# A change to a kernel

A Trainium2 kernel in Tile. Each change is traced through the code before it is run; then its result is given, and at the end why.

## The inputs

The reference program's inputs, by name, type and shape:

~~~text
x: float32 [64, 1024, 14, 14]
L0_conv_w1: float32 [256, 1024, 1, 1]
L0_conv_b1: float32 [256]
L0_conv_g1: float32 [256]
L0_conv_be1: float32 [256]
L0_conv_w2: float32 [256, 256, 3, 3]
L0_conv_b2: float32 [256]
L0_conv_g2: float32 [256]
L0_conv_be2: float32 [256]
L0_conv_w3: float32 [1024, 256, 1, 1]
L0_conv_b3: float32 [1024]
L0_conv_g3: float32 [1024]
L0_conv_be3: float32 [1024]
L0_conv_residual_scale: float32 [1]
L1_conv_w1: float32 [256, 1024, 1, 1]
L1_conv_b1: float32 [256]
L1_conv_g1: float32 [256]
L1_conv_be1: float32 [256]
L1_conv_w2: float32 [256, 256, 3, 3]
L1_conv_b2: float32 [256]
L1_conv_g2: float32 [256]
L1_conv_be2: float32 [256]
L1_conv_w3: float32 [1024, 256, 1, 1]
L1_conv_b3: float32 [1024]
L1_conv_g3: float32 [1024]
L1_conv_be3: float32 [1024]
L1_conv_residual_scale: float32 [1]
~~~

## The kernel

This version passes the check below. Parts that the changes do not touch are left out, as marked.

~~~python
import itertools
from contextlib import ExitStack
from functools import partial
import concourse.bass as bass
import concourse.tile as tile
from concourse import masks, mybir
from concourse._compat import with_exitstack
FP = mybir.dt.float32
AF = mybir.ActivationFunctionType
ALU = mybir.AluOpType
P = 128
N, C, H, W = 64, 1024, 14, 14
HW = H * W
M = 256
CS = C // P
MS = M // P
G = 2
T = N // G
PX = G * HW
WH = W // 2
EPS = 1e-5
NPX = N * HW
CH = 2
NZT = 6
FIRST, LAST = 12, 1
RUN = 3 * P
STEP = 4 * RUN
STEPS = (NPX - (FIRST + LAST) * CH * P) // STEP
LAG = 14
GI = 8
NG = N // GI
GPX = GI * HW
RT, NF = 4, 6
LINE = GI * W
BUFS = dict(ua=3, ub=3, t=2, r=4, sums=3, diffs=4, v=3, ls=3, f=2)
PARTS = 5
FOUR = 0, 2, 3, 4, 5
NKS = [4 if i in FOUR else 5 for i in range(NF)]
NK = max(NKS)
D1D2, D0, D3, D1, D2 = range(5)
SUM, DIFF, D0M2, D3M1 = range(4)
ODD, EVEN = range(2)
COLUMNS = "odd", "even"
B1, G1, BE1, B2, G2, BE2 = (MS * i for i in range(6))
B3, G3, BE3 = (6 * MS + CS * i for i in range(3))
RS = 6 * MS + 3 * CS
NPAR = RS + 1
@with_exitstack
def bottlenecks(ctx: ExitStack, tc: tile.TileContext, x, w1s, w2s, w3s, pars, out):
    nc = tc.nc
    keep = ctx.enter_context(tc.tile_pool(name="keep", bufs=1))
    small = ctx.enter_context(tc.tile_pool(name="small", bufs=2))
    dram = ctx.enter_context(tc.tile_pool(name="dram", bufs=1, space=bass.MemoryType.DRAM))
    y_all = keep.tile([P, MS, NPX], FP, tag="y", name="y")
    y_grp = y_all.rearrange("p s (g h l) -> p s g h l", g=NG, h=H)
    mids = [dram.tile([P, CS * PX], FP, tag=f"mid{t}", name=f"mid{t}") for t in range(T)]
    us = [
        [dram.tile([P, MS, MS, NKS[i], P], FP, tag=f"u{b}_{i}", name=f"u{b}_{i}") for i in range(NF)]
        for b in range(2)
    ]
    def two(t, s):
        j = t % (GI // G)
        return y_grp[:, s, t // (GI // G), :, j * G * W : (j + 1) * G * W]
    class Psum:
        def __init__(self, scope, cycle, **bufs):
            self.pool = scope.enter_context(tc.tile_pool(name="psum", bufs=1, space=bass.MemoryType.PSUM))
            self.cycle, self.bufs = itertools.cycle(cycle), bufs
        def tile(self, n=PX, tag=None):
            tag = tag or next(self.cycle)
            return self.pool.tile([P, 512], FP, tag=tag, name=tag, bufs=self.bufs.get(tag, 1))[:, :n]
    def load_x(pool, b, t, parts=1):
        xt = pool.tile([P, CS, PX], FP, tag="x", name=f"x_{b}_{t}")
        n = CS // parts
        for i in range(parts):
            nc.sync.dma_start(
                out=xt[:, i * n : (i + 1) * n, :].rearrange("p s f -> p (s f)"),
                in_=(x[t] if b == 0 else mids[t])[:, i * n * PX : (i + 1) * n * PX],
            )
        return xt
    def load_w1(pool, b, queue):
        w = pool.tile([P, MS, 2, CS // 2, P], FP, tag="w1", name=f"w1_{b}")
        for h in range(2):
            for o in range(MS):
                queue.dma_start(out=w[:, o, h], in_=w1s[b][:, o, h])
        return w
    def sums_tile(pool, n):
        return pool.tile([P, n, 4 * CS // 2 * P], FP, tag="ws", name="ws")
    def combine(a, s):
        s = s.rearrange("p (i s m) -> p i s m", i=4, m=P)
        s = [s[:, i] for i in range(4)]
        tc.keep_in_program_order(nc.vector.tensor_add(s[0], a[1][0], a[1][1]))
        nc.vector.tensor_sub(s[1], s[0], a[0][0])
        tc.keep_in_program_order(nc.vector.tensor_sub(s[2], a[0][0], a[1][0]))
        nc.vector.tensor_sub(s[3], a[0][1], s[1])
        return a, s
    def combine_w1(w, s):
        return combine([[w[:, o, h] for h in range(2)] for o in range(MS)], s)
    def combine_w3(w, s):
        n = CS // 2
        return combine([[w[:, k, o * n : (o + 1) * n] for k in range(MS)] for o in range(2)], s)
    def load_w3(pool, b):
        w = pool.tile([P, MS, CS, P], FP, tag="w3", name=f"w3_{b}")
        nc.sync.dma_start(out=w, in_=w3s[b])
        return w
    def matmul(*args, **kw):
        tc.keep_in_program_order(nc.tensor.matmul(*args, **kw))
    def filters(eng, b, s, o, spare, pinned=False):
        first, second = spare
        w, n = 3 * P, NK * P
        g = first[:, : 3 * w].rearrange("p (r m) -> p r m", r=3)
        even, quad = first[:, 3 * w : 4 * w], first[:, 4 * w : 5 * w]
        rest, twice = first[:, 5 * w + n :], second[:, 4 * n : 4 * n + w]
        nc.sync.dma_start(out=g, in_=w2s[b][:, s, o])
        yield
        def scaled(to, v, by):
            eng.tensor_scalar(to, v, by, None, ALU.mult)
        ins = eng.tensor_tensor(even, g[:, 0], g[:, 2], ALU.add)
        if pinned:
            tc.keep_in_program_order(ins)
        scaled(quad, g[:, 2], 4.0)
        eng.tensor_tensor(quad, quad, g[:, 0], ALU.add)
        scaled(twice, g[:, 1], 2.0)
        parts = {
            0: (g[:, 0], None, None, 1.0 / 4),
            1: (even, g[:, 1], ALU.add, -1.0 / 6),
            2: (even, g[:, 1], ALU.subtract, -1.0 / 6),
            3: (quad, twice, ALU.add, 1.0 / 24),
            4: (quad, twice, ALU.subtract, 1.0 / 24),
            5: (g[:, 2], None, None, 1.0),
        }
        for i, (row, more, op, by) in parts.items():
            u = second[:, (i - 1) * n :] if more is not None else first[:, 3 * w :][:, (2 * w if i == 0 else 0) :]
            u = u[:, : NKS[i] * P].rearrange("p (k m) -> p k m", k=NKS[i])
            if more is not None:
                v = rest[:, :w]
                eng.tensor_tensor(v, row, more, op)
                row = v
            if i in FOUR:
                r0, r1, r2 = (row[:, k * P : (k + 1) * P] for k in range(3))
                ends = rest[:, w : w + P]
                eng.tensor_tensor(ends, r0, r2, ALU.add)
                eng.tensor_tensor(u[:, SUM], ends, r1, ALU.add)
                eng.tensor_tensor(u[:, DIFF], ends, r1, ALU.subtract)
                scaled(u[:, SUM : DIFF + 1], u[:, SUM : DIFF + 1], 0.5 * by)
                scaled(u[:, D0M2], r0, -by)
                scaled(u[:, D3M1], r2, by)
            else:
                row = row.rearrange("p (k m) -> p k m", k=3)
                scaled(u[:, D0 : D3 + 1], row[:, 0::2], by)
                scaled(u[:, D1D2], row[:, 1], by)
                eng.tensor_tensor(
                    u[:, D1 : D2 + 1], u[:, D0 : D3 + 1], u[:, D1D2 : D1D2 + 1].to_broadcast([P, 2, P]), ALU.subtract
                )
            nc.gpsimd.dma_start(out=us[b][i][:, s, o], in_=u)
            yield
    class Seven:
        def bank(self, tag):
            return self.psum.tile(self.n, self.prefix + tag)
        def p1(self):
            self.y = self.bank("y")
            yield from self.product(self.y, self.a[0][0], self.b[0][0], True)
            self.after1()
        def p2(self):
            self.x = self.bank("x")
            yield from self.product(self.x, self.a[0][1], self.b[1][0], True)
            self.after2()
        def p3(self):
            yield from self.product(self.p, self.s[3], self.b[1][1], False)
            self.after3()
        def p4(self):
            yield from self.product(self.y, self.a[1][1], self.t4, False)
            self.after4()
        def p5(self):
            self.p = self.bank("p")
            yield from self.product(self.p, self.s[0], self.t1, True)
            self.after5()
        def p6(self):
            yield from self.product(self.y, self.s[1], self.t2, False)
            self.after6()
        def p7(self):
            yield from self.product(self.y, self.s[2], self.t3, False)
            self.after7()
        def last(self):
            yield from self.p3()
            yield from self.p4()
    def stream(items):
        before = None
        for now in items:
            yield from now.p1()
            if before is not None:
                yield from before.last()
            yield from now.p6()
            if before is not None:
                before.end()
            yield from now.p2()
            yield from now.p5()
            yield from now.p7()
            before = now
        yield from before.last()
        before.end()
    def act(*args, **kw):
        tc.keep_in_program_order(nc.scalar.activation(*args, **kw))
    class Conv1(Seven):
        prefix = "a"
        def __init__(self, psum, pool, xs, ts, w1, par, stats):
            self.psum, self.pool, self.ts, self.par, self.stats = psum, pool, ts, par, stats
            self.a, self.s = w1
            self.n = n = len(xs) * PX // 2
            px = [slice(0, n)] * 2 if len(xs) == 2 else [slice(0, n), slice(n, 2 * n)]
            self.b = [
                [xt[:, h * CS // 2 : (h + 1) * CS // 2, p] for xt, p in zip((xs[0], xs[-1]), px)] for h in range(2)
            ]
        def sum(self, i):
            return self.pool.tile([P, CS // 2, self.n], FP, tag=f"at{i}", name=f"at{i}")
        def product(self, bank, w, b, start):
            n = CS // 2
            for i in range(n):
                matmul(bank, w[:, i, :], b[:, i, :], start=start and i == 0, stop=i == n - 1, skip_group_check=True)
                yield
        def saved(self, tag):
            v = self.pool.tile([P, self.n], FP, tag=tag, name=tag)
            act(v, self.y, AF.Copy)
            return v
        def last(self):
            yield from self.p4()
            yield from self.p3()
        def end(self):
            if self.ts[-1] == T - 1 - len(self.ts):
                summarize(self.stats, T // 2 - 1, T - len(self.ts), PX)
        def result(self, o, i, bank, more=None):
            bias = self.par[:, B1 + o : B1 + o + 1]
            if len(self.ts) == 2:
                y = whole = two(self.ts[i], o)
            else:
                whole = two(self.ts[0], o)
                y = whole[:, i * H // 2 : (i + 1) * H // 2]
            ps, more = (v and v.rearrange("p (h l) -> p h l", l=G * W) for v in (bank, more))
            if more is None:
                act(y, ps, AF.Identity, bias=bias)
            else:
                nc.vector.scalar_tensor_tensor(y, ps, bias, more, ALU.add, ALU.add)
            if len(self.ts) == 2 or o != i:
                nc.vector.bn_stats(self.stats[:, o, self.ts[i % len(self.ts)], :], whole)
        def after1(self):
            self.u1 = self.saved("au1")
            self.t1, self.t2, self.t3 = (self.sum(i) for i in range(1, 4))
            nc.vector.tensor_sub(self.t3, self.b[1][1], self.b[0][1])
            nc.vector.tensor_add(self.t2, self.t3, self.b[0][0])
            nc.vector.tensor_sub(self.t1, self.b[0][1], self.b[0][0])
        def after2(self):
            self.result(0, 0, self.x, self.u1)
        def after3(self):
            self.result(0, 1, self.p, self.u2)
        def after4(self):
            self.result(1, 0, self.y)
        def after5(self):
            pass
        def after6(self):
            self.u2 = self.saved("au2")
            self.t4 = self.sum(4)
            nc.vector.tensor_sub(self.t4, self.b[1][0], self.t2)
        def after7(self):
            self.result(1, 1, self.p, self.saved("au3"))
    def column_sums(pool, ys, n):
        sums = []
        for i in range(4):
            v = pool.tile([P, n], FP, tag=f"ct{i}", name=f"ct{i}", bufs=2 if i > 1 else 1)
            sums.append(v.rearrange("p (h l) -> p h l", l=G * W))
        t1, t2, t3, t4 = sums
        nc.vector.tensor_sub(t3, ys[1][1], ys[0][1])
        nc.vector.tensor_add(t2, t3, ys[0][0])
        nc.vector.tensor_sub(t1, ys[0][1], ys[0][0])
        nc.vector.tensor_sub(t4, ys[1][0], t2)
        return sums
    class Conv3(Seven):
        prefix = "c"
        def __init__(self, psum, pool, xt, q, n, ys, sums, w3, aff, to):
            self.psum, self.pool, self.xt, self.n = psum, pool, xt, n
            self.o, self.to = (q, q + CS // 2), to
            (a, s), (self.scale, self.shift) = w3, aff
            self.a, self.s = [[w[:, q] for w in row] for row in a], [w[:, q] for w in s]
            self.b, (self.t1, self.t2, self.t3, self.t4) = ys, sums
            self.u12 = pool.tile([P, 2 * n], FP, tag="cu12", name="cu12", bufs=2)
        def product(self, bank, w, b, start):
            matmul(
                bank.rearrange("p (h l) -> p h l", l=G * W), w, b, start=start, stop=True, skip_group_check=True
            )
            yield
        def saved(self, v, row):
            o = self.o[row]
            act(v, self.y, AF.Identity, scale=self.scale[:, o : o + 1])
            return v
        def part(self, row, i):
            return self.xt[:, self.o[row], i * self.n : (i + 1) * self.n]
        def add(self, row, i, bank):
            o, v = self.o[row], self.part(row, i)
            nc.vector.scalar_tensor_tensor(v, bank, self.scale[:, o : o + 1], v, ALU.mult, ALU.add)
        def relu(self, row):
            o = self.o[row]
            v = self.xt[:, o, :]
            act(v, v, AF.Relu, bias=self.shift[:, o : o + 1])
        def after1(self):
            self.saved(self.u12[:, : self.n], 0)
        def after6(self):
            self.saved(self.u12[:, self.n :], 0)
        def after2(self):
            self.add(0, 0, self.x)
        def after5(self):
            self.add(1, 1, self.p)
        def after7(self):
            u3 = self.saved(self.pool.tile([P, self.n], FP, tag="cu3", name="cu3", bufs=2), 1)
            nc.gpsimd.tensor_add(self.part(1, 1), self.part(1, 1), u3)
        def after3(self):
            self.add(0, 1, self.p)
            v = self.xt[:, self.o[0], :]
            nc.gpsimd.tensor_add(v, v, self.u12)
        def after4(self):
            self.add(1, 0, self.y)
        def end(self):
            for row in range(2):
                self.relu(row)
            if self.to is not None:
                nc.scalar.dma_start(out=self.to, in_=self.xt.rearrange("p s f -> p (s f)"))
    class Conv3Pair(Conv3):
        def part(self, row, i):
            return self.xt[i][:, self.o[row], :]
        def after3(self):
            self.add(0, 1, self.p)
            for i in range(2):
                v = self.part(0, i)
                nc.gpsimd.tensor_add(v, v, self.u12[:, i * self.n : (i + 1) * self.n])
        def end(self):
            for i in range(2):
                o, v = self.o[0], self.part(0, i)
                act(v, v, AF.Relu, bias=self.shift[:, o : o + 1])
        def go_out(self):
            for i in range(2):
                o, v = self.o[1], self.part(1, i)
                tc.keep_in_program_order(
                    nc.vector.tensor_scalar(v, v, self.shift[:, o : o + 1], 0.0, ALU.add, ALU.max)
                )
            q, step = self.o[0], CS // 2
            for i in range(2):
                nc.sync.dma_start(
                    out=self.to[i].rearrange("p (s f) -> p s f", s=CS)[:, q::step, :], in_=self.xt[i][:, q::step, :]
                )
    def plain_conv1(psum, t, xt, a, par, stats):
        banks = [psum.tile() for o in range(MS)]
        for h in range(2):
            for o, ps in enumerate(banks):
                for s in range(CS // 2):
                    matmul(ps, a[o][h][:, s], xt[:, h * CS // 2 + s], start=h + s == 0, stop=h + s == CS // 2)
        for o, ps in enumerate(banks):
            y = two(t, o)
            nc.scalar.activation(
                y, ps.rearrange("p (h l) -> p h l", h=H), AF.Identity, bias=par[:, B1 + o : B1 + o + 1]
            )
            nc.vector.bn_stats(stats[:, o, t, :], y)
    def norm(s, y, aff, act=nc.scalar.activation):
        scale, shift = aff
        act(y, y, AF.Relu, bias=shift[:, s : s + 1], scale=scale[:, s : s + 1])
    def norm_vector(s, y, aff):
        scale, shift = aff
        nc.vector.tensor_scalar(y, y, scale[:, s : s + 1], shift[:, s : s + 1], ALU.mult, ALU.add)
        nc.vector.tensor_scalar(y, y, 0.0, None, ALU.max)
    def conv2(psum, pool, b, par, aff, stats):
        order = (1, 2), (3, 4), (NF - 1, 0)
        pairs = [(g, p) for g in range(NG) for p in order]
        each = list(itertools.product(range(MS), range(MS)))
        for tag in COLUMNS * 2:
            n = MS * RT * GI * WH
            matmul(psum.tile(n, tag), ident, ident[:, :1].to_broadcast([P, n]), start=True, stop=True)
        full = RT - 1
        moments = small.tile([P, MS, 2, NG - 2], FP, tag="moments", name="moments")
        center = small.tile([P, MS], FP, tag="center", name="center")
        first_stats = pool.tile([P, MS, PARTS, nc.vector.BN_STATS_DIM], FP, tag="first_stats", name="first_stats")
        idle = pool.tile([P, GPX], FP, tag="idle", name="idle")
        def rows(g, s, k, first, end):
            return y_grp[:, s, g, 4 * first + k - 1 : 4 * end + k - 4 : 4, :]
        def new(tag, tiles=RT):
            v = pool.tile([P, MS * RT * LINE], FP, tag=tag, name=tag, bufs=BUFS.get(tag, 1))
            return v[:, : MS * tiles * LINE].rearrange("p (s r l) -> p s r l", s=MS, r=tiles)
        def last(to, g, k, by, s=slice(0, MS)):
            nc.scalar.activation(to[:, s, RT - 1, :], y_grp[:, s, g, 4 * (RT - 1) + k - 1, :], AF.Copy, scale=by)
        def stt(to, a, by, c):
            nc.vector.scalar_tensor_tensor(to, a, by, c, ALU.mult, ALU.add)
        def combine(g, pair, between=None):
            ra, rb = (new("r", full if pair[0] == 3 else RT) for i in range(2))
            def ready(i, r):
                lines = (full if i in (3, 4) else RT) * GI
                r = r.rearrange("p s r (i w) -> p s (r i) w", i=GI)
                def half(tag):
                    return pool.tile([P, MS, RT * GI, WH], FP, tag=tag, name=tag, bufs=BUFS[tag])[:, :, :lines]
                sums, diffs = half("sums"), None
                nc.vector.tensor_add(sums, r[:, :, :, WH:], r[:, :, :, :WH])
                if i in FOUR:
                    diffs = half("diffs")
                    nc.gpsimd.tensor_sub(diffs, r[:, :, :, :WH], r[:, :, :, WH:])
                    v = pool.tile([P, MS * RT * GI * W], FP, tag="v", name="v", bufs=BUFS["v"])
# ... lines 400 to 409 left out
                for tag, a, e in (("ua", 0, 1), ("ub", 1, NKS[i])):
                    n = MS * MS * (NK - 1 if a else 1) * P
                    v = pool.tile([P, n], FP, tag=tag, name=tag, bufs=BUFS[tag])
# ... lines 413 to 457 left out
        class Products:
            def __init__(self, i, lines, r, sums, diffs, u, first):
                self.i, self.lines, self.n = i, lines, lines * WH
                self.r, self.sums, self.diffs, self.u, self.first = r, sums, diffs, u, first
                self.four = i in FOUR
            def bank(self, tag):
                return psum.tile(MS * self.n, tag).rearrange("p (o n) -> p o n", o=MS)
            def filter(self, s, o, k):
                return self.u[1][:, s, o, k - 1] if k else self.u[0][:, s, o, 0]
            def whole(self, tag, k, v):
                to = self.bank(tag)
                for o, s in each:
                    matmul(
                        to[:, o], self.filter(s, o, k), v[:, s].rearrange("p l c -> p (l c)"),
                        start=(s == 0), stop=(s == MS - 1),
                    )
                return to
            def biased(self, to, m):
                for v in to:
                    if self.i == 1:
                        for o in range(MS):
                            nc.scalar.activation(v[:, o], m[:, o], AF.Identity, bias=par[:, B2 + o : B2 + o + 1])
                    else:
                        nc.scalar.activation(v, m, AF.Copy)
            def later(self, k, v, op):
                l = self.whole("l", k, v)
                ls = pool.tile([P, MS * RT * GI * WH], FP, tag="ls", name="ls", bufs=BUFS["ls"])
                self.ls, self.op = ls[:, : MS * self.n].rearrange("p (o n) -> p o n", o=MS), op
                self.biased([self.ls], l)
            def start(self):
                self.ls = None
                self.banks = {q: self.bank(COLUMNS[q]) for q in (EVEN, ODD)}
                if not self.first:
                    self.biased(self.banks.values(), self.whole("m", 0, self.sums))
            def middle(self):
                if self.four:
                    self.later(DIFF, self.diffs, ALU.subtract)
# ... lines 495 to 516 left out
            def column(self, q, v=None):
                v = self.banks[q] if v is None else v
                return v.rearrange("p o (l c) -> p (o l) c", c=WH)
            def add(self, q, to, v):
                nc.vector.tensor_tensor(to, v, self.column(q, self.ls), ALU.add if q == EVEN else self.op)
        def half(f, q):
            return f.rearrange("p o r (i q c) -> p q (o r i) c", i=GI, q=2)[:, q]
        def outputs(c):
            f = new("f", c.lines // GI)
            for q in c.banks:
                c.add(q, half(f, q), c.column(q))
            return f
        def finish():
# ... lines 530 to 532 left out
                def stat(k, lines):
                    if to is not None:
                        for o in range(MS):
                            nc.vector.bn_stats(to[:, o, k, :], lines[:, o])
# ... lines 537 to 584 left out
            yield
        def entry(half, count, mean, var):
            to = stats[:, :, 0, 3 * half : 3 * half + 3]
            nc.vector.memset(to[:, :, 0], float(count))
            nc.vector.tensor_copy(to[:, :, 1], mean)
            nc.vector.tensor_scalar(to[:, :, 2], var, float(count), None, ALU.mult)
        def begin():
            mv = small.tile([P, MS, nc.vector.BN_AGGR_DIM], FP, tag="mv_first", name="mv_first")
            for o in range(MS):
                nc.vector.bn_aggr(mv[:, o, :], first_stats[:, o].rearrange("p t f -> p (t f)"))
            nc.vector.tensor_scalar(center, mv[:, :, 0], -1.0, None, ALU.mult)
            entry(0, GPX, mv[:, :, 0], mv[:, :, 1])
        def moment(g, o, k):
            act(
                idle, y_all[:, o, g * GPX : (g + 1) * GPX], (AF.Identity, AF.Square)[k], bias=center[:, o : o + 1],
                accum_out=moments[:, o, k, g - 1 : g],
            )
        def merge():
            n = GPX * (NG - 2)
            m = small.tile([P, MS, 2], FP, tag="m12", name="m12")
            for o in range(MS):
                nc.vector.tensor_reduce(m[:, o], moments[:, o], mybir.AxisListType.X, ALU.add)
            nc.vector.tensor_scalar(m, m, 1.0 / n, None, ALU.mult)
            var = small.tile([P, MS], FP, tag="m12var", name="m12var")
            nc.vector.tensor_mul(var, m[:, :, 0], m[:, :, 0])
            nc.vector.tensor_sub(var, m[:, :, 1], var)
            nc.vector.tensor_sub(m[:, :, 0], m[:, :, 0], center)
            entry(1, n, m[:, :, 0], var)
        top = 8
        norm(0, y_grp[:, 0, 0], aff)
        norm_vector(1, y_grp[:, 1, 0, :top], aff)
        def items():
            for g, pair in pairs:
                first = (g, pair) == pairs[0]
                for item in combine(g, pair, partial(norm, 1, y_grp[:, 1, 0, top:], aff) if first else None):
                    yield item
        def long_work(g, k):
            if g + 1 < NG and k in (1, 2):
                norm(k - 1, y_grp[:, k - 1, g + 1], aff, act)
                return
            i = (0, None, None, 1, 2, 3)[k] if g + 1 < NG else k
            if g > 1 and i < 4:
                moment(g - 1, i // 2, i % 2)
# ... lines 628 to 647 left out
    def conv3(psum, t, o, w3):
        ps = psum.tile()
        for s in range(MS):
            matmul(
                ps.rearrange("p (h l) -> p h l", h=H), w3[:, s, o, :], two(t, s), start=(s == 0), stop=(s == MS - 1)
            )
        return ps
    def gram(psum, pool, homes, aff, less, beside):
        g0, g1 = psum.tile(M + 1, "cp"), psum.tile(P + 1, "ap")
        zts = [pool.tile([P, CH, M + 1], FP, tag=f"zt{i}", name=f"zt{i}") for i in range(NZT)]
# ... lines 658 to 667 left out
        def spread(k):
            x = homes[k % 2][:, : MS * STEP].rearrange("p (s j f) -> p s j f", s=MS, j=4)
            for i, j in itertools.product(range(4), range(4)):
                queue = nc.gpsimd if (4 * i + j) % 8 in (2, 5, 7) else nc.sync
                a = start + k * STEP + i * RUN
                queue.dma_start(out=x[32 * i : 32 * i + 32, :, j], in_=y_all[32 * j : 32 * j + 32, :, a : a + RUN])
            return x.rearrange("p s j f -> p (s j) f")
        def by_tensor(a):
            tp = psum.tile(CH * M)
# ... lines 677 to 687 left out
        def by_vector(x, i):
            zt = next(zts)
            tc.keep_in_program_order(
                nc.vector.transpose(
                    zt[:, :, :M].rearrange("p b (n c) -> p b n c", c=32),
                    x[:, :, i * CH * 32 : (i + 1) * CH * 32].rearrange("p n (b r) -> p b n r", r=32),
                )
            )
            return zt
        def pairs():
            for i in range(FIRST):
                yield by_tensor(i * CH * P)
            for k in range(STEPS):
                x = ready.pop(0)
                for i in range(RUN // (CH * 32)):
                    yield by_vector(x, i)
                if k + 2 < STEPS:
                    ready.append(spread(k + 2))
            for i in range(LAST):
                yield by_tensor(NPX - (LAST - i) * CH * P)
        ready = [spread(k) for k in range(2)]
        total = NPX // (CH * P)
        before = None
        for k, zt in enumerate(itertools.chain(pairs(), (None,))):
            if before is not None:
                for c in range(CH):
                    first, last = k == 1 and c == 0, k == total and c == CH - 1
                    matmul(g0, before[:, c, 0:P], before[:, c, :], start=first, stop=last)
                    matmul(g1, before[:, c, P:M], before[:, c, P:], start=first, stop=last)
            before = zt
            if k in beside:
                beside[k]()
        return g0, g1
    def conv3_stats(psum, one, grams, w3, mv):
        g0p, g1p = grams
        g0 = one.tile([P, M + 1], FP, tag="g0", name="g0")
        g1 = one.tile([P, P + 1], FP, tag="g1", name="g1")
        off = one.tile([P, P], FP, tag="goff", name="goff")
        nc.vector.tensor_scalar(g0, g0p, 1.0 / NPX, None, ALU.mult)
        nc.scalar.activation(g1, g1p, AF.Copy, scale=1.0 / NPX)
        nc.vector.tensor_scalar(off, g0[:, P:M], 2.0, None, ALU.mult)
        means = g0[:, M:], g1[:, P:]
        quad = psum.tile(2 * CS, "ax").rearrange("p (o k) -> p o k", k=2)
        ones = one.tile([P, 1], FP, tag="ones", name="ones")
        nc.vector.memset(ones, 1.0)
        half = CS // 2
        q = one.tile([P, MS, C], FP, tag="q", name="q")
        for h in range(2):
            cols = slice(h * half, (h + 1) * half)
            t0, t1 = psum.tile(half * P), psum.tile(half * P)
            matmul(t0, g0[:, 0:P], w3[:, 0, cols, :], start=True, stop=True)
            matmul(t1, off, w3[:, 0, cols, :], start=True, stop=False)
            matmul(t1, g1[:, 0:P], w3[:, 1, cols, :], start=False, stop=True)
            qs = [q[:, s, h * half * P : (h + 1) * half * P] for s in range(MS)]
            for s, t in ((0, t0), (1, t1)):
                nc.vector.tensor_mul(qs[s], t, w3[:, s, cols, :].rearrange("p o c -> p (o c)"))
            nc.vector.tensor_add(qs[0], qs[0], qs[1])
        for o in range(CS):
            for s in range(MS):
                matmul(quad[:, o, 0:1], w3[:, s, o, :], means[s], start=(s == 0), stop=(s == MS - 1))
        for o in range(CS):
            matmul(quad[:, o, 1:2], q[:, 0, o * P : (o + 1) * P], ones, start=True, stop=True)
        nc.vector.tensor_copy(mv, quad)
        sq = small.tile([P, CS], FP, tag="sq", name="sq")
        nc.vector.tensor_mul(sq, mv[:, :, 0], mv[:, :, 0])
        nc.vector.tensor_sub(mv[:, :, 1], mv[:, :, 1], sq)
    def residual(psum, xt, b, t, w3, aff, made=()):
        scale, shift = aff
        to = mids[t] if b == 0 else out[t]
        step = 2 if b == 1 and t == T - 1 else CS
        for o in range(CS):
            ps = made[o] if o < len(made) else conv3(psum, t, o, w3)
            v = xt[:, o, :]
            nc.vector.scalar_tensor_tensor(v, ps, scale[:, o : o + 1], v, ALU.mult, ALU.add)
            nc.scalar.activation(v, v, AF.Relu, bias=shift[:, o : o + 1])
            if (o + 1) % step == 0:
                queue = nc.gpsimd if step == CS else nc.sync
                queue.dma_start(
                    out=to[:, (o + 1 - step) * PX : (o + 1) * PX],
                    in_=xt[:, o + 1 - step : o + 1, :].rearrange("p s f -> p (s f)"),
                )
    def final(psum, pool, xpool, xs, a, w3, aff):
        units = []
        def pairs():
            for t in range(1, T - 1, 2):
                ys = [[two(t + i, s) for i in range(2)] for s in range(MS)]
                sums = column_sums(pool, ys, PX)
                for q in range(CS // 2):
                    units.append(Conv3Pair(psum, pool, xs[t : t + 2], q, PX, ys, sums, w3, aff, out[t : t + 2]))
                    yield units[-1]
                    while len(units) > 2:
                        units.pop(0).go_out()
                    if q == 1:
                        for i in range(len(xs), min(t + 5, T)):
                            xs.append(load_x(xpool, 1, i))
        for _ in stream(pairs()):
            pass
        for unit in units:
            unit.go_out()
        residual(psum, xs[T - 1], 1, T - 1, a, aff)
    def fused(psum, pool, xpool, xs, w1, w3, aff, par, stats):
        def last_convs():
            for t in range(1, T):
                if t + 1 < T:
                    xs.append(load_x(xpool, 0, t + 1))
                ys = [[two(t, s)[:, i * H // 2 : (i + 1) * H // 2] for i in range(2)] for s in range(MS)]
                n = PX // 2
                sums = column_sums(pool, ys, n)
                for q in range(CS // 2):
                    yield Conv3(psum, pool, xs[t], q, n, ys, sums, w3, aff, mids[t] if q == CS // 2 - 1 else None)
        def first_convs():
            for t in range(T):
                yield Conv1(psum, pool, xs[t : t + 1], (t,), w1, par, stats)
        a, c = stream(first_convs()), stream(last_convs())
        for i in range(LAG):
            next(c)
        while True:
            more = next(a, "end"), next(c, "end")
            if more == ("end", "end"):
                break
    def stats_tile(n, name):
        return keep.tile([P, n, T, nc.vector.BN_STATS_DIM], FP, tag=f"stats{n}", name=name)
    def summarize(stats, half, end, count):
        n = stats.shape[1]
        mv = small.tile([P, n, 2, nc.vector.BN_AGGR_DIM], FP, tag=f"part{n}", name="part")
        bounds = 0, half, end
# ... lines 814 to 818 left out
        for h in range(2):
            to, c = stats[:, :, end - 1, 3 * h : 3 * h + 3], float(count * (bounds[h + 1] - bounds[h]))
            nc.vector.memset(to[:, :, 0:1], c)
            nc.vector.tensor_copy(to[:, :, 1:2], mv[:, :, h, 0:1])
            nc.vector.tensor_scalar(to[:, :, 2:3], mv[:, :, h, 1:2], c, None, ALU.mult)
    def aggregate(stats, first):
        n = stats.shape[1]
        mv = small.tile([P, n, nc.vector.BN_AGGR_DIM], FP, tag=f"mv{n}", name="mv")
        for o in range(n):
            nc.vector.bn_aggr(mv[:, o, :], stats[:, o, first:, :].rearrange("p t f -> p (t f)"))
        return mv
    def affine(mv, n, par, g, be, conv_bias=None):
        def tl(name):
            return small.tile([P, n], FP, tag=f"{name}{n}", name=name)
        v, sd, r, q = tl("v"), tl("sd"), tl("r"), tl("q")
        nc.scalar.activation(sd, mv[:, :, 1], AF.Sqrt, bias=eps)
        nc.vector.tensor_scalar(v, mv[:, :, 1], EPS, None, ALU.add)
        nc.vector.reciprocal(r, sd)
        nc.vector.tensor_mul(q, r, v)
        nc.vector.scalar_tensor_tensor(q, q, -0.5, r, ALU.mult, ALU.mult)
        nc.vector.scalar_tensor_tensor(r, q, 1.5, r, ALU.add, ALU.mult)
        scale, shift = tl("scale"), tl("shift")
        nc.vector.tensor_mul(scale, r, par[:, g : g + n])
        if conv_bias is None:
            off = mv[:, :, 0]
        else:
            off = tl("off")
            bias = par[:, conv_bias : conv_bias + n]
            nc.vector.tensor_add(off, mv[:, :, 0], bias)
            nc.vector.tensor_sub(off, off, bias)
        nc.vector.scalar_tensor_tensor(shift, off, -1.0, scale, ALU.mult, ALU.mult)
        nc.vector.tensor_add(shift, shift, par[:, be : be + n])
        return scale, shift
    def softplus(par):
        a = par[:, RS : RS + 1]
        def tl(name):
            return small.tile([P, 1], FP, tag=name, name=name)
        u, w, l, d, z = tl("u"), tl("w"), tl("l"), tl("d"), tl("z")
        nc.vector.tensor_scalar(u, a, -1.0, None, ALU.mult)
        nc.vector.tensor_tensor(u, u, a, ALU.min)
        nc.scalar.activation(u, u, AF.Exp)
        nc.vector.tensor_scalar(w, u, 1.0, None, ALU.add)
        nc.scalar.activation(l, w, AF.Ln)
        nc.vector.tensor_scalar(d, w, 1.0, None, ALU.subtract)
        nc.vector.tensor_scalar(z, d, 0.0, None, ALU.is_equal)
        nc.vector.tensor_add(d, d, z)
# ... lines 865 to 872 left out
    ident = keep.tile([P, P], FP, tag="ident", name="ident")
    eps = keep.tile([P, 1], FP, tag="eps", name="eps")
# ... lines 875 to 877 left out
    with tc.tile_pool(name="first", bufs=1) as one, tc.tile_pool(
        name="first_x", bufs=4
    ) as xpool, ExitStack() as scope:
        psum = Psum(scope, ["ps"], ps=4, ay=2)
        w1 = load_w1(one, 0, nc.scalar)
        pair = [load_x(xpool, 0, t, 4 if t == 0 else 2) for t in range(2)]
        for b in range(2):
            p = keep.tile([P, NPAR], FP, tag=f"par{b}", name=f"par{b}")
            nc.scalar.dma_start(out=p, in_=pars[b][:, :NPAR])
            par.append(p)
        masks.make_identity(nc, ident)
        w1 = combine_w1(w1, sums_tile(one, 1)[:, 0])
        for t, xt in enumerate(pair):
            plain_conv1(psum, t, xt, w1[0], par[0], stats1)
        spare = [y_all[:, i, NPX - CS * PX :] for i in range(MS)]
        pieces = [(0, 0, 0), (0, 0, 1), (0, 1, 0), (0, 1, 1), (1, 0, 0), (1, 0, 1)]
        work = itertools.chain.from_iterable(filters(nc.vector, *piece, spare) for piece in pieces)
        total, free = (1 + NF) * len(pieces), T // 2 - 1 - CS // MS
        def items():
            for i, t in enumerate(range(2, T, 2)):
                xs = [load_x(xpool, 0, t + i) for i in range(2)]
                yield Conv1(psum, one, xs, (t, t + 1), w1, par[0], stats1)
                if i < free:
                    for _ in itertools.islice(work, total * (i + 1) // free - total * i // free):
                        pass
        for _ in stream(items()):
            pass
    for b in range(2):
        pb = par[b]
        sp = softplus(pb)
        minus_c = keep.tile([P, MS], FP, tag="minus_c", name="minus_c")
        nc.vector.tensor_scalar(minus_c, pb[:, BE2 : BE2 + MS], 0.0, -1.0, ALU.max, ALU.mult)
        aff = affine(aggregate(stats1, T - 3 + b), MS, pb, G1, BE1)
        stats2 = keep.tile([P, MS, 1 + PARTS, nc.vector.BN_STATS_DIM], FP, tag="stats2", name=f"stats2_{b}")
        with tc.tile_pool(name=f"conv2_{b}", bufs=1) as pool, ExitStack() as scope:
            conv2(Psum(scope, ["l"], l=2, m=2, odd=2, even=2), pool, b, pb, aff, stats2)
        with tc.tile_pool(name=f"last_{b}", bufs=1) as one, tc.tile_pool(
            name=f"last_x_{b}", bufs=4 if b == 0 else 5
        ) as xpool:
            w3 = load_w3(one, b)
            if b == 0:
                w1 = load_w1(one, b + 1, nc.sync)
            aff = affine(aggregate(stats2, 0), MS, pb, G2, BE2)
            with ExitStack() as scope:
                if b == 0:
                    psum = Psum(scope, ["cy", "ay", "cx", "cy", "ay"], cy=2, ay=2)
                else:
                    psum = Psum(scope, ["cy", "cx"], cy=2, cx=2, cp=2)
                with tc.tile_pool(name=f"gram_{b}", bufs=1) as pool:
                    def less(k, y):
                        if b == 0 and y.shape[-1] == GPX:
                            nc.scalar.activation(y, y, AF.Identity, bias=minus_c[:, k : k + 1])
                        else:
                            nc.vector.tensor_scalar(y, y, minus_c[:, k : k + 1], None, ALU.add)
                    def x_tile(name):
                        return xpool.tile([P, CS * PX], FP, tag="x", name=name)
                    ws = sums_tile(one, 2 - b)
                    homes = [x_tile("home") if b else ws.rearrange("p i n -> p (i n)"), x_tile("home")]
                    weights = []
                    def combined():
                        if b == 0:
                            weights.append(combine_w1(w1, ws[:, 1]))
                        weights.append(combine_w3(w3, ws[:, 0]))
                    beside = {FIRST + STEPS * RUN // (CH * 32): combined}
                    if b == 0:
                        second = x_tile("spare")
                        work = [filters(nc.vector, 1, 1, o, (x_tile("spare"), second), pinned=True) for o in range(MS)]
                        for piece in work:
                            next(piece)
                        work = itertools.chain.from_iterable(work)
                        beside.update({1 + 3 * i: partial(next, work) for i in range(MS * NF)})
                    grams = gram(psum, pool, homes, aff, less, beside)
                    made = [conv3(psum, 0, o, w3) for o in range(2)]
                    mv3 = small.tile([P, CS, nc.vector.BN_AGGR_DIM], FP, tag="mv3", name="mv3")
                    conv3_stats(psum, pool, grams, w3, mv3)
                aff = affine(mv3, CS, pb, G3, BE3, conv_bias=B3)
                for a in aff:
                    nc.vector.tensor_scalar(a, a, sp, None, ALU.mult)
                xs = [load_x(xpool, b, t) for t in range(2 if b == 0 else 5)]
                residual(psum, xs[0], b, 0, w3, aff, made)
                with tc.tile_pool(name=f"rest_{b}", bufs=1) as pool:
                    if b == 1:
                        final(psum, pool, xpool, xs, w3, *weights, aff)
                        return
                    stats1 = stats_tile(MS, f"stats1_{b + 1}")
                    fused(psum, pool, xpool, xs, *weights, aff, par[b + 1], stats1)
def kernel(**inputs):
# ... lines 965 to 967 left out
    def packed(b):
        def get(name):
            return np.asarray(inputs[f"L{b}_conv_{name}"])
        cols = [get(n).reshape(P, MS) for n in ("b1", "g1", "be1", "b2", "g2", "be2")]
        cols += [get(n).reshape(P, CS) for n in ("b3", "g3", "be3")]
        cols.append(np.broadcast_to(get("residual_scale").reshape(1, 1), (P, 1)))
        w1 = get("w1").reshape(P, MS, P, CS).transpose(2, 3, 1, 0)
        w1 = w1.reshape(P, 2, CS // 2, MS, P).transpose(0, 3, 1, 2, 4)
        w2 = get("w2").reshape(P, MS, P, MS, 3, 3).transpose(2, 3, 4, 5, 1, 0)
        w2 = w2.transpose(0, 1, 4, 2, 3, 5).reshape(P, MS, MS, 3, 3 * P)
        w3 = get("w3").reshape(P, CS, P, MS).transpose(2, 3, 1, 0)
        return {f"w1_{b}": w1, f"w2_{b}": w2, f"w3_{b}": w3, f"par_{b}": np.concatenate(cols, axis=1)}
    x = np.asarray(inputs["x"]).reshape(T, G, P, CS, H, WH, 2)[..., ::-1].transpose(0, 2, 3, 4, 1, 6, 5)
    arrays = {"x": x.reshape(T, P, CS * PX), **packed(0), **packed(1)}
    arrays = {f"in_{k}": np.ascontiguousarray(v) for k, v in arrays.items()}
    nc = bacc.Bacc("TRN2", target_bir_lowering=False, num_devices=1)
    aps = {
        k: nc.dram_tensor(k, v.shape, mybir.dt.from_np(v.dtype), kind="ExternalInput").ap()
        for k, v in arrays.items()
    }
    out = nc.dram_tensor("out", (T, P, CS * PX), FP, kind="ExternalOutput").ap()
# ... lines 989 to 996 left out
~~~

## The check

Each version is built for the chip and then run in the instruction-level simulator with its race detector on. The run must end, and the outputs must be finite and agree with the reference within bounds. A version can fail by a data race, a semaphore race, a deadlock, NaN or inf, wrong values, a read of memory that it has not written, or a refusal by the build. The simulator fills memory that was never written with NaN and refuses most reads of bytes that still belong to an earlier tile. Tile gives a tile its slot at its first write; tiles of one tag take their slots in the order in which the code first writes them, while other ready work may be reordered; a deadlock over slots is found when the kernel is built.

## Change 1, to the kernel above

~~~diff
--- before.py
+++ after.py
@@ -22,7 +22,7 @@
 NPX = N * HW
 CH = 2
 NZT = 6
-FIRST, LAST = 12, 1
+FIRST, LAST = 7, 0
 RUN = 3 * P
 STEP = 4 * RUN
 STEPS = (NPX - (FIRST + LAST) * CH * P) // STEP
@@ -37,6 +37,7 @@
 FOUR = 0, 2, 3, 4, 5
 NKS = [4 if i in FOUR else 5 for i in range(NF)]
 NK = max(NKS)
+FSTEPS = 11
 D1D2, D0, D3, D1, D2 = range(5)
 SUM, DIFF, D0M2, D3M1 = range(4)
 ODD, EVEN = range(2)
@@ -104,54 +105,73 @@
         return w
     def matmul(*args, **kw):
         tc.keep_in_program_order(nc.tensor.matmul(*args, **kw))
-    def filters(eng, b, s, o, spare, pinned=False):
+    def filters(pieces, spare):
         first, second = spare
-        w, n = 3 * P, NK * P
-        g = first[:, : 3 * w].rearrange("p (r m) -> p r m", r=3)
-        even, quad = first[:, 3 * w : 4 * w], first[:, 4 * w : 5 * w]
-        rest, twice = first[:, 5 * w + n :], second[:, 4 * n : 4 * n + w]
-        nc.sync.dma_start(out=g, in_=w2s[b][:, s, o])
-        yield
-        def scaled(to, v, by):
-            eng.tensor_scalar(to, v, by, None, ALU.mult)
-        ins = eng.tensor_tensor(even, g[:, 0], g[:, 2], ALU.add)
-        if pinned:
+        n, w = 4 * P, 3 * P
+        def view(v, a, k):
+            return v[:, a * P : (a + k) * P].rearrange("p (k m) -> p k m", m=P)
+        rows = first[:, : 3 * n].rearrange("p (r k m) -> p r k m", r=3, m=P)
+        c2, c4, c3 = (view(first, 12 + 4 * i, 4) for i in range(3))
+        c1 = view(second, 18, 5)
+        loads = []
+        def load(piece):
+            b, s, o = piece
+            g = second[:, len(loads) % 2 * 3 * w :][:, : 3 * w]
+            nc.sync.dma_start(out=g.rearrange("p (r m) -> p r m", r=3), in_=w2s[b][:, s, o])
+            loads.append(g.rearrange("p (r k m) -> p r k m", r=3, m=P))
+        def run(ins):
             tc.keep_in_program_order(ins)
-        scaled(quad, g[:, 2], 4.0)
-        eng.tensor_tensor(quad, quad, g[:, 0], ALU.add)
-        scaled(twice, g[:, 1], 2.0)
-        parts = {
-            0: (g[:, 0], None, None, 1.0 / 4),
-            1: (even, g[:, 1], ALU.add, -1.0 / 6),
-            2: (even, g[:, 1], ALU.subtract, -1.0 / 6),
-            3: (quad, twice, ALU.add, 1.0 / 24),
-            4: (quad, twice, ALU.subtract, 1.0 / 24),
-            5: (g[:, 2], None, None, 1.0),
-        }
-        for i, (row, more, op, by) in parts.items():
-            u = second[:, (i - 1) * n :] if more is not None else first[:, 3 * w :][:, (2 * w if i == 0 else 0) :]
-            u = u[:, : NKS[i] * P].rearrange("p (k m) -> p k m", k=NKS[i])
-            if more is not None:
-                v = rest[:, :w]
-                eng.tensor_tensor(v, row, more, op)
-                row = v
-            if i in FOUR:
-                r0, r1, r2 = (row[:, k * P : (k + 1) * P] for k in range(3))
-                ends = rest[:, w : w + P]
-                eng.tensor_tensor(ends, r0, r2, ALU.add)
-                eng.tensor_tensor(u[:, SUM], ends, r1, ALU.add)
-                eng.tensor_tensor(u[:, DIFF], ends, r1, ALU.subtract)
-                scaled(u[:, SUM : DIFF + 1], u[:, SUM : DIFF + 1], 0.5 * by)
-                scaled(u[:, D0M2], r0, -by)
-                scaled(u[:, D3M1], r2, by)
-            else:
-                row = row.rearrange("p (k m) -> p k m", k=3)
-                scaled(u[:, D0 : D3 + 1], row[:, 0::2], by)
-                scaled(u[:, D1D2], row[:, 1], by)
-                eng.tensor_tensor(
-                    u[:, D1 : D2 + 1], u[:, D0 : D3 + 1], u[:, D1D2 : D1D2 + 1].to_broadcast([P, 2, P]), ALU.subtract
-                )
-            nc.gpsimd.dma_start(out=us[b][i][:, s, o], in_=u)
+        def sums(to, a, b, op):
+            run(nc.vector.tensor_tensor(to, a, b, op))
+        def sums_with(to, a, by, b):
+            run(nc.vector.scalar_tensor_tensor(to, a, by, b, ALU.mult, ALU.add))
+        load(pieces[0])
+        for piece, following in itertools.zip_longest(pieces, pieces[1:]):
+            b, s, o = piece
+            g = loads[-1]
+            def scaled(v, by):
+                act(v, v, AF.Copy, scale=by)
+            def out(i, u, a=0):
+                nc.gpsimd.dma_start(out=us[b][i][:, s, o, a : a + u.shape[1]], in_=u)
+            act(rows[:, :, D0M2], g[:, :, 0], AF.Copy, scale=-2.0)
+            act(rows[:, :, D3M1], g[:, :, 2], AF.Copy, scale=2.0)
+            sums(rows[:, :, SUM], g[:, :, 0], g[:, :, 2], ALU.add)
+            yield
+            sums(rows[:, :, DIFF], rows[:, :, SUM], g[:, :, 1], ALU.subtract)
+            yield
+            sums(rows[:, :, SUM], rows[:, :, SUM], g[:, :, 1], ALU.add)
+            if following is not None:
+                load(following)
+            yield
+            r0, r1, r2 = (rows[:, i] for i in range(3))
+            sums(c2, r0, r2, ALU.add)
+            yield
+            sums_with(c4, r2, 4.0, r0)
+            scaled(r0, 1.0 / 8)
+            out(0, r0)
+            yield
+            sums(c2, c2, r1, ALU.subtract)
+            scaled(r2, 1.0 / 2)
+            out(5, r2)
+            yield
+            sums_with(c3, r1, 2.0, c4)
+            scaled(c2, -1.0 / 12)
+            out(2, c2)
+            yield
+            sums_with(c4, r1, -2.0, c4)
+            scaled(c3, 1.0 / 48)
+            out(3, c3)
+            yield
+            sums(g[:, 0], g[:, 0], g[:, 2], ALU.add)
+            scaled(c4, 1.0 / 48)
+            out(4, c4)
+            yield
+            sums(c1[:, :3], g[:, 0], g[:, 1], ALU.add)
+            yield
+            sums(c1[:, 3:], c1[:, 0:3:2], c1[:, 1:2].to_broadcast([P, 2, P]), ALU.subtract)
+            scaled(c1, -1.0 / 6)
+            for to, a, e in ((D0, 0, 1), (D1D2, 1, 2), (D3, 2, 5)):
+                out(1, c1[:, a:e], to)
             yield
     class Seven:
         def bank(self, tag):
@@ -183,18 +203,24 @@
         def last(self):
             yield from self.p3()
             yield from self.p4()
-    def stream(items):
+    def stream(items, beside=lambda: None):
         before = None
         for now in items:
             yield from now.p1()
             if before is not None:
+                beside()
                 yield from before.last()
+                beside()
             yield from now.p6()
             if before is not None:
                 before.end()
+            beside()
             yield from now.p2()
+            beside()
             yield from now.p5()
+            beside()
             yield from now.p7()
+            beside()
             before = now
         yield from before.last()
         before.end()
@@ -890,17 +916,18 @@
         for t, xt in enumerate(pair):
             plain_conv1(psum, t, xt, w1[0], par[0], stats1)
         spare = [y_all[:, i, NPX - CS * PX :] for i in range(MS)]
-        pieces = [(0, 0, 0), (0, 0, 1), (0, 1, 0), (0, 1, 1), (1, 0, 0), (1, 0, 1)]
-        work = itertools.chain.from_iterable(filters(nc.vector, *piece, spare) for piece in pieces)
-        total, free = (1 + NF) * len(pieces), T // 2 - 1 - CS // MS
+        pieces = list(itertools.product(range(2), range(MS), range(MS)))
+        work = filters(pieces, spare)
+        total, calls, count = FSTEPS * len(pieces), 6 * (T // 2 - 1 - CS // MS), itertools.count(1)
+        def beside():
+            i = next(count)
+            for _ in itertools.islice(work, total * i // calls - total * (i - 1) // calls):
+                pass
         def items():
-            for i, t in enumerate(range(2, T, 2)):
+            for t in range(2, T, 2):
                 xs = [load_x(xpool, 0, t + i) for i in range(2)]
                 yield Conv1(psum, one, xs, (t, t + 1), w1, par[0], stats1)
-                if i < free:
-                    for _ in itertools.islice(work, total * (i + 1) // free - total * i // free):
-                        pass
-        for _ in stream(items()):
+        for _ in stream(items(), beside):
             pass
     for b in range(2):
         pb = par[b]
@@ -925,10 +952,7 @@
                     psum = Psum(scope, ["cy", "cx"], cy=2, cx=2, cp=2)
                 with tc.tile_pool(name=f"gram_{b}", bufs=1) as pool:
                     def less(k, y):
-                        if b == 0 and y.shape[-1] == GPX:
-                            nc.scalar.activation(y, y, AF.Identity, bias=minus_c[:, k : k + 1])
-                        else:
-                            nc.vector.tensor_scalar(y, y, minus_c[:, k : k + 1], None, ALU.add)
+                        nc.vector.tensor_scalar(y, y, minus_c[:, k : k + 1], None, ALU.add)
                     def x_tile(name):
                         return xpool.tile([P, CS * PX], FP, tag="x", name=name)
                     ws = sums_tile(one, 2 - b)
@@ -939,13 +963,6 @@
                             weights.append(combine_w1(w1, ws[:, 1]))
                         weights.append(combine_w3(w3, ws[:, 0]))
                     beside = {FIRST + STEPS * RUN // (CH * 32): combined}
-                    if b == 0:
-                        second = x_tile("spare")
-                        work = [filters(nc.vector, 1, 1, o, (x_tile("spare"), second), pinned=True) for o in range(MS)]
-                        for piece in work:
-                            next(piece)
-                        work = itertools.chain.from_iterable(work)
-                        beside.update({1 + 3 * i: partial(next, work) for i in range(MS * NF)})
                     grams = gram(psum, pool, homes, aff, less, beside)
                     made = [conv3(psum, 0, o, w3) for o in range(2)]
                     mv3 = small.tile([P, CS, nc.vector.BN_AGGR_DIM], FP, tag="mv3", name="mv3")
~~~

### Trace

**Step 1. The hunks in order.**
- H1: `FIRST, LAST = 7, 0`. It alters `STEPS`, the `gram` loop counts, the `beside` key and how often `by_tensor` draws from the PSUM tag cycle.
- H2: `FSTEPS = 11`, the number of yields per filter piece.
- H3: `filters` is rewritten over `spare` (two views of `y_all`), with pinned Vector and Scalar work, a double-buffered load, and stores to `us`.
- H4: `stream` gains six `beside()` calls per item.
- H5: all eight pieces run in the first phase, spread over 66 calls.
- H6: `less` always runs on Vector.
- H7: the two pieces in the b=0 gram go, with their three tag "x" tiles.

**Step 2. H1 counts.** (12544 − 7·256)/1536 = 10752/1536 = 7 exactly. Pairs: 7 + 7·6 = 49 = `total`. The enumeration runs k = 0..49, with None at 49. The key `FIRST + STEPS * RUN // (CH * 32)` is 7 + 42 = 49, so `combined` still runs, after the last gram matmul is written. `last = k == total` holds at 49. `spread` uses `MS * STEP` = 3072 columns; homes have 3136 (x tile) or 4096 (`ws`, b=0). `spread(k + 2)` stops at k = 6, which uses home 0. `combined` overwrites `ws` only after that step's six transposes, and Tile orders the WAR. The definition of `start` is left out.

**Step 3. H3 layout.** In `first`, rows take 0..1535, c2 1536..2047, c4 2048..2559, c3 2560..3071, all within 3136. In `second`, loads sit at 0..1151 and 1152..2303, c1 at 2304..2943. They are disjoint. The load view `"p (r m) -> p r m", r=3` gives m = 384, matching `w2s`.

**Step 4. H3 values.** Are any read after being scaled? Rows hold SUM = g0+g2+g1, DIFF = g0+g2−g1, −2·g0 and 2·g2, twice the old form, so the scales must be half of `by`: 1/8, −1/12, 1/48, 1/48, 1/2. All match. c2 and c4 read r0 before `scaled(r0, 1.0 / 8)`; c4 reads r2 before `scaled(r2, 1.0 / 2)`; r1 is never scaled. c3 = 4r2+r0+2r1 is taken before c4 loses 2r1.
For i=1, c1 = tap0, tap1, tap2, tap0−tap1, tap2−tap1. The stores place c1[0] at D0=1, c1[1] at D1D2=0 and c1[2:5] at 2..4: the old order tap1, tap0, tap2, d, d. Values agree.

**Step 5. H3 double buffer.** Piece 0 loads half 0; piece 1 is loaded at piece 0's third stage into half 1; piece 2 goes into half 0 during piece 1, after piece 0's c1 read it in program order. `g = loads[-1]` is captured before the following load. The last piece has `following` None and skips. Operands are fp32 SBUF on Vector and Scalar, starting at partition 0; the stores are plain gpsimd copies without a cast.

**Step 6. H4 and H5: is the work done before `y_all`'s tail is taken?** Spare is columns 9408 onward, groups 6 and 7, so t ≥ 24, item 11. Yields per piece counted: 11, hence 88. `calls` = 6·(16−1−4) = 66. Item 0 makes 4 calls, items 1 to 10 make 6 each: 64. Item 11 makes call 65 after p1 and call 66 after the previous item's `last()`. Its first `result` is `after2`, later. At i=66 the quota reaches 88, so all of it is emitted before that write, and tracked dependences on `y_all` order the bytes. Later calls take from an exhausted generator, harmlessly. `fused` and `final` use the default lambda, and rebinding `beside` later does not touch the object already passed.

**Step 7. H6 and H7.** `less` on Vector changes no value; its callers are left out. Removing the gram filters leaves `us[1]` fully written: pieces (1,1,0) and (1,1,1) are now in the product. Three x slots are freed, and no wait is needed for them.

**Step 8. Back to H1: what does the tag cycle do?** For b=0: `Psum(scope, ["cy", "ay", "cx", "cy", "ay"], cy=2, ay=2)`. `self.bufs.get(tag, 1)` gives "cx" one slot. With "cp", "ap" and "ax" the total is 2+2+1+1+1+1 = 8 banks, full. The printed draw in `by_tensor` is `tp = psum.tile(CH * M)`, 512 columns, which holds the four 128-wide transposes of one pair. g0 and g1 use explicit tags and do not advance the cycle; `by_vector` draws nothing.

Before: 13 draws, next index 3. `made` takes indices 3 and 4: cy, ay. `conv3_stats` draws t0,t1 = cy, ay and then cx, cy. One cy is held by made[0], the other is freed after half 0's `tensor_mul`, so the last cy fits. That agrees with the passing version.

After: 7 draws, next index 2. `made` takes indices 2 and 3: made[0] = cx, made[1] = cy. `conv3_stats` h=0: t0 = ay, t1 = cy. h=1: t0 = ay, t1 = index 2 = cx.

**Step 9. Can cx be freed before half 1's t1 is written?** The only reader of made[0] is in `residual`: `nc.vector.scalar_tensor_tensor(v, ps, scale[:, o : o + 1], v, ...)`. It needs `scale`, from `aff = affine(mv3, ...)`. `mv3` is written by `nc.vector.tensor_copy(mv, quad)`, and `quad[:, o, 1:2]` for o = 4..7 reads `q`, the second half of which is `tensor_mul(qs[s], t, ...)` with t = t1 of h=1. So t1 waits for made[0]'s slot, made[0]'s reader waits for `aff`, and `aff` waits for t1. No reordering helps: tiles of one tag are first written in code order, made[0] before t1. The cycle is in the data.

**Step 10. Could a left-out line undo the count?** Parts of `by_tensor` and `gram` are not printed. A second cycle draw per `by_tensor` would change the index (14 mod 5 = 4, harmless), but the printed 512-column tile already fills a bank for the whole pair. The printed lines give one draw. For b=1 the cycle is cy, cx with two slots each; `made` takes cx, cy and the stats alternate through the second slots, so no block arises there.

**Step 11. Weighing.** Filter arithmetic, buffers and timing hold. The changed number of transposes through the TensorE shifts which PSUM tag `made[0]` gets, and the single-slot "cx" is then requested by `conv3_stats` while its holder waits on that result. This is certain on every schedule and met while the kernel is built, before any data question. The forecast is a slot deadlock.

Verdict before the run: it deadlocks (chance of passing: 8 in 100).

### Result

The version deadlocked.

~~~text
DeadlockException: Deadlock detected!
Tile cx_4181 (needed by I-4183, InstMatmult from kernel.py::107) is waiting for a slot of tag 'cx' (without tag= or offset=, a tile's tag is its name) of pool 'psum' (bufs=1); all of that tag's slots are held by cx_4155.
Tile x_0_4_4558 (needed by I-4559, InstDMACopy from kernel.py::76) is waiting for a slot of tag 'x' of pool 'last_x_0' (bufs=4); all of that tag's slots are held by x_0_0_4237, x_0_1_4239, x_0_2_4280, x_0_3_4404.
If the tiles on a line above must be live at the same time, raise bufs= for their tag or give some of them another tag.
  line 1006, in kernel: with tile.TileContext(nc) as tc:
~~~

## Trying a fix

Steps 8 and 9 found this fault: `cx_4155` is `made[0]`, `cx_4181` the last `t1` of `conv3_stats`, in a tag with bufs=1. The `x_0_4_4558` line follows, since `x_0_0_4237` awaits `residual`. The b=0 cycle needs starting where seven draws leave thirteen's tags.

~~~diff
--- before.py
+++ after.py
@@ -948,5 +948,5 @@
             with ExitStack() as scope:
                 if b == 0:
-                    psum = Psum(scope, ["cy", "ay", "cx", "cy", "ay"], cy=2, ay=2)
+                    psum = Psum(scope, ["ay", "cx", "cy", "ay", "cy"], cy=2, ay=2)
                 else:
                     psum = Psum(scope, ["cy", "cx"], cy=2, cx=2, cp=2)
~~~

Seven draws now leave index 2, so `made` takes cy, ay and `conv3_stats` cy, ay, cx, cy, the passing kernel's order; `residual` also continues as before. Banks stay at eight, and b=1 keeps its parity, 13 and 7 both being odd. What remains is a data fault in the rewritten filters, or in left-out lines of `gram`, that the deadlock hid; steps 3 to 6 found none, so passing is likely. Chance of passing: 89 in 100.

The patched version passed the check.

The run confirms that the rotated cycle lets the build finish and that outputs pass; the patched version was not run on a chip. The patch cures the fault, adds no tag and gives up no part of the change. No hunk was tested alone. The order of tags still rests on `FIRST + LAST`, so a count that leaves index 1 of the rotated cycle would give `made[0]` the tag "cx" again and need a new rotation. The absence of a fault in the left-out lines of `gram` was not known when forecast.

## Why change 1 failed

The rule that decides comes from the code: a single slot cannot serve a tile when the reader of the tile that holds it waits for the new tile's result. Tiles of one tag are first written in code order, so no schedule escapes. Before the change, the count of draws protected these lines: `made` took tags with two slots, and `conv3_stats` drew the single "cx" with no long-lived holder in it.

On a chip. The build stops while the instructions are being ordered, so no program exists and nothing reaches a chip.

The trace in hindsight. The forecast was right, and steps 8 and 9 decided it. Step 10 took one draw per call from a partly left-out `by_tensor` and `gram`; the stall on cx agrees with that count, and so does the pass of the patched version. The doubts on the filter rewrite, its 88 stages in 66 calls and the reuse of `y_all` could not be settled by a build that stopped. The patched version keeps those lines and passed, which answers them for this check.

To carry over. When a change alters how many tiles are drawn from a shared cycle of PSUM tags, recompute the index modulo the cycle length, and check that no tag whose slots, one or more, are all held by long-lived tiles is drawn again by work that the readers of all those tiles depend on.
